# A change to a kernel

A Trainium2 kernel in raw Bass. Each change is traced through the code before it is run; then its result is given, and at the end why.

## The inputs

The reference program's inputs, by name, type and shape:

~~~text
x: float32 [128, 64, 128]
adj: float32 [128, 64, 64]
L0_gnn_W1: float32 [128, 64]
L0_gnn_b1: float32 [128]
L0_gnn_W2: float32 [128, 128]
L0_gnn_b2: float32 [128]
L0_gnn_Wa: float32 [128, 128]
L0_gnn_Wd1: float32 [128, 128]
L0_gnn_bd1: float32 [128]
L0_gnn_Wd2: float32 [128, 128]
L0_gnn_bd2: float32 [128]
L1_gnn_W: float32 [128, 128]
L1_gnn_b_lin: float32 [128]
L1_gnn_att_w1: float32 [128, 256]
L1_gnn_att_b1: float32 [128]
L1_gnn_att_w2: float32 [1, 128]
L1_gnn_att_b2: float32 [1]
L1_gnn_mlp_w1: float32 [128, 256]
L1_gnn_mlp_b1: float32 [128]
L1_gnn_mlp_w2: float32 [128, 128]
L1_gnn_mlp_b2: float32 [128]
L2_gnn_W: float32 [128, 128]
L2_gnn_b: float32 [128]
L3_gnn_W_msg: float32 [256, 128]
L3_gnn_W_upd: float32 [256, 128]
~~~

## The kernel

This version passes the check below.

~~~python
from contextlib import ExitStack
import concourse.bass as bass
import numpy as np
from concourse import mybir
F32 = mybir.dt.float32
I32 = mybir.dt.int32
ALU = mybir.AluOpType
ACT = mybir.ActivationFunctionType
AX = mybir.AxisListType.X
P = 128
GRAPHS, NODES = 128, 64
NG = 64
CUTOFF = 5.0
TILES = GRAPHS // 2
PAIRS = NODES * NODES
BANK = 512
GT = 8
GROUPS = TILES // GT
GB = GT * P // BANK
CHAINS = 8 // (2 * GB)
LN2 = float(np.log(2.0))
OFFSETS = np.linspace(0.0, CUTOFF, NG, dtype=np.float32)
COEFF = float(np.float32(-0.5) / ((OFFSETS[1] - OFFSETS[0]) * (OFFSETS[1] - OFFSETS[0])))
EXP_CAP = 2.0 ** 60
MIN_NORM = 1e-15
MAX_NORM = 1.0 - 0.004
ONE_LESS = 1.0 - 1e-7
SMALL_SQ = 1.0 / 64
LN_EPS = 1e-5
class Chain:
    def __init__(self, nc, sem, name, apart):
        self.nc, self.sem, self.done, self.apart = nc, sem(name), 0, apart
        self.signals = {"load": sem(name + "_load"), "store": sem(name + "_store")}
        self.signalled = {"load": 0, "store": 0}
        self.steps = None
    def step(self, engine, emit):
        if self.steps is not None:
            self.steps.append((engine, emit))
            return
        if self.done:
            engine.wait_ge(self.sem, self.done)
        emit().then_inc(self.sem, 1)
        self.done += 1
    def transfer(self, kind, pairs, wait=True):
        signal, sp = self.signals[kind], self.nc.sync
        self.signalled[kind] += 16 * len(pairs)
        upto = self.signalled[kind]
        def go():
            for dst, src in pairs:
                sp.dma_start(dst, src).then_inc(signal, 16)
            if wait:
                sp.wait_ge(signal, self.total(kind, upto))
                sp.sem_inc(self.apart, 1)
            return sp.nop()
        self.step(sp, go)
    def through(self, kind):
        signal, sp, upto = self.signals[kind], self.nc.sync, self.signalled[kind]
        def go():
            sp.wait_ge(signal, self.total(kind, upto))
            sp.sem_inc(self.apart, 1)
            return sp.nop()
        self.step(sp, go)
    def total(self, kind, upto):
        if self.steps is None:
            return upto
        return self.turn * (self.signalled[kind] - self.before[kind]) + upto
def loop_together(nc, turns, chains, body):
    with nc.Fori(0, turns) as turn:
        for n, c in enumerate(chains):
            c.turn, c.steps, c.before = turn, [], dict(c.signalled)
            body(turn, n)
        per = len(chains[0].steps)
        for k in range(per):
            for c in chains:
                engine, emit = c.steps[k]
                engine.wait_ge(c.sem, turn * per + (c.done + k))
                if engine is nc.sync:
                    engine.sem_inc(c.apart, 1)
                emit().then_inc(c.sem, 1)
    for c in chains:
        c.done += turns * per
        c.steps = None
        for kind in c.signalled:
            c.signalled[kind] = c.before[kind] + turns * (c.signalled[kind] - c.before[kind])
def build(nc, t, out):
    V, A, PE, GP, SP = nc.vector, nc.scalar, nc.tensor, nc.gpsimd, nc.sync
    ctx = ExitStack()
    with ctx:
        def sem(name):
            return ctx.enter_context(nc.semaphore(name))
        def sb(name, shape, dt=F32, where=ctx):
            return where.enter_context(nc.sbuf_tensor(name, shape, dt))
        def dram(name, shape):
            return nc.dram_tensor(name, shape, F32, kind="Internal").ap()
        PS = ctx.enter_context(nc.psum_tensor("PS", [P, 8, BANK], F32))
        def tiles(ap):
            return ap.rearrange("(t p) d -> p t d", p=P)
        x_in = tiles(t["x"].rearrange("b n d -> (b n) d"))
        x_out = tiles(out.rearrange("b n d -> (b n) d"))
        adj_pairs = t["adj"].rearrange("b i j -> b (i j)")
        adj_rows = tiles(t["adj"].rearrange("b i j -> (b i) j"))
        adjT_rows = tiles(t["adjT"].rearrange("b j i -> (b j) i"))
        adj_sq = dram("adj_sq", [GRAPHS, PAIRS])
        x1_d = dram("x1_d", [GRAPHS * NODES, P])
        h_d = dram("h_d", [GRAPHS * NODES, P])
        hw_d = dram("hw_d", [GRAPHS * NODES, P])
        hs_d = dram("hs_d", [GRAPHS * NODES, P])
        att_d = dram("att_d", [GRAPHS * NODES, NODES])
        apart = sem("apart")
        chains = [Chain(nc, sem, f"chain_{n}", apart) for n in range(CHAINS)]
        cur = [chains[0], 0]
        def v(emit): cur[0].step(V, emit)
        def a(emit): cur[0].step(A, emit)
        def pe(emit): cur[0].step(PE, emit)
        def gp(emit): cur[0].step(GP, emit)
        def together(body):
            def one(turn, n):
                cur[0], cur[1] = chains[n], n
                body(turn * CHAINS + n, n)
            loop_together(nc, GROUPS // CHAINS, chains, one)
            cur[0], cur[1] = chains[0], 0
        def load(pairs): cur[0].transfer("load", pairs)
        def store(pairs, wait=False): cur[0].transfer("store", pairs, wait)
        def stored(): cur[0].through("store")
        def const(name, shape):
            return sb(name, shape)
        W = {n: const("w_" + n, [P, P]) for n in
             ("WaT", "W2T", "Wd1T", "Wd2T", "WT", "Wm1LT", "Wm1RT", "Wm2T", "Wg", "Wmsg_s", "Wmsg_r", "Wub", "WsT", "WrT")}
        WrlT = const("WrlT", [P, 2 * P])
        W3 = const("W3", [P, 3 * P])
        W1pad = const("W1pad", [P, 2, P])
        w2sel = const("w2sel", [P, 64])
        cols = {n: const("c_" + n, [P, 1]) for n in
                ("b1", "b1l", "b2", "bd1", "bd1l", "att_b1", "mlp_b1", "att_w2", "att_b2", "off", "hb2")}
        rows = {n: const("r_" + n, [P, P]) for n in ("bd2", "hb", "mlp_b2", "L2_b")}
        ident = const("ident", [P, P])
        ones = const("ones", [P, NODES])
        big = sb("big", [P, TILES * P])
        rfT = big
        x2_all = const("x2_all", [P, TILES])
        cs_all = const("cs_all", [P, TILES])
        smalls = [const(f"small{n}", [P, 30, GT]) for n in range(CHAINS)]
        tmpc = const("tmpc", [P, 8])
        off_i = sb("off_i", [P, 1], I32)
        gp(lambda: GP.memset(ident[:], 0.0))
        gp(lambda: GP.affine_select(out=ident[:], in_=ident[:], compare_op=ALU.not_equal, fill=1.0,
                                    base=0, pattern=[[-1, P]], channel_multiplier=1))
        gp(lambda: GP.memset(ones[:], 1.0))
        gp(lambda: GP.memset(W1pad[:], 0.0))
        gp(lambda: GP.memset(w2sel[:], 0.0))
        gp(lambda: GP.iota(off_i[0:NG, :], [[0, 1]], base=0, channel_multiplier=1))
        gp(lambda: GP.iota(off_i[NG:P, :], [[0, 1]], base=0, channel_multiplier=1))
        def column(ap):
            return ap.rearrange("(p o) -> p o", o=1)
        def across(ap):
            return ap.rearrange("(o n) -> o n", o=1).broadcast_to([P, ap.shape[0]])
        load([
            (W["WaT"][:], t["WaT"]), (W["W2T"][:], t["W2T"]), (W["Wd1T"][:], t["Wd1T"]),
            (W["Wd2T"][:], t["Wd2T"]), (W["WT"][:], t["WT"]), (W["Wm2T"][:], t["Wm2T"]),
            (W["Wm1LT"][:], t["Wm1T"][0:P, :]), (W["Wm1RT"][:], t["Wm1T"][P:2 * P, :]),
            (W["Wg"][:], t["L2_gnn_W"]),
            (W["Wmsg_s"][:], t["L3_gnn_W_msg"][0:P, :]), (W["Wmsg_r"][:], t["L3_gnn_W_msg"][P:2 * P, :]),
            (W["Wub"][:], t["L3_gnn_W_upd"][P:2 * P, :]), (W3[:, P:2 * P], t["L3_gnn_W_upd"][0:P, :]),
            (WrlT[:, 0:P], t["WattT"][P:2 * P, :]), (WrlT[:, P:2 * P], t["WattT"][0:P, :]),
            (W1pad[0:NG, 0, :], t["W1T"]), (W1pad[NG:P, 1, :], t["W1T"]),
            (cols["b1"][:], column(t["L0_gnn_b1"])), (cols["b2"][:], column(t["L0_gnn_b2"])),
            (cols["bd1"][:], column(t["L0_gnn_bd1"])), (cols["att_b1"][:], column(t["L1_gnn_att_b1"])),
            (cols["mlp_b1"][:], column(t["L1_gnn_mlp_b1"])),
            (cols["att_w2"][:], t["L1_gnn_att_w2"].rearrange("o p -> p o")),
            (cols["att_b2"][:], across(t["L1_gnn_att_b2"])),
            (rows["bd2"][:], across(t["L0_gnn_bd2"])), (rows["hb"][:], across(t["L1_gnn_b_lin"])),
            (rows["mlp_b2"][:], across(t["L1_gnn_mlp_b2"])), (rows["L2_b"][:], across(t["L2_gnn_b"])),
        ])
        v(lambda: V.tensor_copy(w2sel[:, 32:33], cols["att_w2"][:]))
        v(lambda: V.tensor_copy(cols["off"][:], off_i[:]))
        v(lambda: V.tensor_scalar(cols["off"][:], cols["off"][:], -CUTOFF, 1.0 / (NG - 1), ALU.mult, ALU.mult))
        v(lambda: V.tensor_scalar(cols["b1l"][:], cols["b1"][:], -LN2, None, ALU.add))
        v(lambda: V.tensor_scalar(cols["bd1l"][:], cols["bd1"][:], -LN2, None, ALU.add))
        v(lambda: V.tensor_scalar(cols["att_b2"][:], cols["att_b2"][:], 0.5, None, ALU.mult))
        pe(lambda: PE.transpose(PS[:, 0, 0:P], W["Wmsg_s"][:], ident[:]))
        pe(lambda: PE.transpose(PS[:, 1, 0:P], W["Wmsg_r"][:], ident[:]))
        v(lambda: V.tensor_copy(W["WsT"][:], PS[:, 0, 0:P]))
        v(lambda: V.tensor_copy(W["WrT"][:], PS[:, 1, 0:P]))
        pe(lambda: PE.matmul(PS[:, 0, 0:P], W["WsT"][:], W["Wub"][:], start=True, stop=True))
        pe(lambda: PE.matmul(PS[:, 1, 0:P], W["WrT"][:], W["Wub"][:], start=True, stop=True))
        v(lambda: V.tensor_copy(W3[:, 0:P], PS[:, 0, 0:P]))
        v(lambda: V.tensor_copy(W3[:, 2 * P:3 * P], PS[:, 1, 0:P]))
        def ts(o, i, s1, op0, s2=None, op1=None):
            if op1 is None:
                v(lambda: V.tensor_scalar(o, i, s1, None, op0))
            else:
                v(lambda: V.tensor_scalar(o, i, s1, s2, op0, op1))
        def tt(o, x, y, op):
            v(lambda: V.tensor_tensor(o, x, y, op))
        def stt(o, x, s, y, op0, op1):
            v(lambda: V.scalar_tensor_tensor(o, x, s, y, op0, op1))
        def recip(o, i):
            v(lambda: V.reciprocal(o, i))
        def act(o, i, f, scale=1.0, bias=0.0):
            a(lambda: A.activation(o, i, f, bias=bias, scale=scale))
        def rsum(o, i):
            v(lambda: V.tensor_reduce(o, i, AX, ALU.add))
        def series(o, q):
            ts(o, q, 1.0 / 11, ALU.mult)
            for d in (9, 7, 5, 3):
                stt(o, o, 1.0 / d, q, ALU.add, ALU.mult)
            ts(o, o, 1.0, ALU.add)
        def artanh_over(o, q, z, ratio, m, w):
            act(w, ratio, ACT.Ln)
            ts(m, z, 0.1, ALU.max)
            recip(m, m)
            stt(w, w, 0.5, m, ALU.mult, ALU.mult)
            series(o, q)
            tt(w, w, o, ALU.subtract)
            ts(m, q, SMALL_SQ, ALU.is_ge)
            tt(w, w, m, ALU.mult)
            tt(o, o, w, ALU.add)
        def artanh(o, z, q, ratio, m, w):
            ts(m, z, -1.0, ALU.mult, 1.0, ALU.add)
            recip(m, m)
            stt(ratio, z, 1.0, m, ALU.add, ALU.mult)
            tt(q, z, z, ALU.mult)
            artanh_over(o, q, z, ratio, m, w)
            tt(o, o, z, ALU.mult)
        with ExitStack() as c0:
            sq = sb("sq0", [P, P], where=c0)
            tt(sq[:], rows["hb"][:], rows["hb"][:], ALU.mult)
            rsum(tmpc[:, 0:1], sq[:])
            act(tmpc[:, 1:2], tmpc[:, 0:1], ACT.Sqrt)
            ts(tmpc[:, 1:2], tmpc[:, 1:2], MIN_NORM, ALU.max)
            recip(tmpc[:, 2:3], tmpc[:, 1:2])
            act(tmpc[:, 3:4], tmpc[:, 1:2], ACT.Tanh)
            ts(tmpc[:, 3:4], tmpc[:, 3:4], MAX_NORM, ALU.min)
            tt(tmpc[:, 3:4], tmpc[:, 3:4], tmpc[:, 2:3], ALU.mult)
            ts(rows["hb"][:], rows["hb"][:], tmpc[:, 3:4], ALU.mult)
            tt(sq[:], rows["hb"][:], rows["hb"][:], ALU.mult)
            rsum(cols["hb2"][:], sq[:])
            ad = sb("ad", [P, PAIRS], where=c0)
            load([(ad[:], adj_pairs)])
            tt(ad[:], ad[:], ad[:], ALU.mult)
            store([(adj_sq, ad[:])], wait=True)
        def bc(col):
            return col.unsqueeze(2).broadcast_to([P, GT, P])
        def brow(row):
            return row[:].unsqueeze(1).broadcast_to([P, GT, P])
        def flat(buf):
            return buf[:].rearrange("p t d -> p (t d)")
        def S(n):
            return smalls[cur[1]][:, n, :]
        def place(n, width=P):
            first = (2 * cur[1] + n) * GB
            return PS[:, first:first + GB * width // P, :].rearrange("p b (t d) -> p (b t) d", d=width)
        def columns(n):
            return place(n).rearrange("p t d -> p (t d)")
        def norm_relu(X, XC, SQ, H, extra=None):
            rsum(S(0), X[:])
            ts(S(0), S(0), 1.0 / P, ALU.mult)
            tt(XC[:], X[:], bc(S(0)), ALU.subtract)
            squares(S(1), XC, SQ)
            ts(S(1), S(1), 1.0 / P, ALU.mult, LN_EPS, ALU.add)
            act(S(1), S(1), ACT.Sqrt)
            recip(S(1), S(1))
            if extra is not None:
                tt(S(1), S(1), extra, ALU.mult)
            stt(H[:], XC[:], 0.0, bc(S(1)), ALU.max, ALU.mult)
        def turn_tiles(SRC, n, DST):
            to = place(n)
            def go():
                for k in range(GT):
                    last = PE.transpose(to[:, k, :], SRC[:, k, :], ident[:])
                return last
            pe(go)
            act(flat(DST), columns(n), ACT.Copy)
        def wide(at, parts):
            to = columns(at)
            def go():
                for c in range(GB):
                    for n, (w, cols_of) in enumerate(parts):
                        last = PE.matmul(to[:, c * BANK:(c + 1) * BANK], w, cols_of(c),
                                         start=n == 0, stop=n == len(parts) - 1)
                return last
            pe(go)
        def half(buf):
            return lambda c: flat(buf)[:, c * BANK:(c + 1) * BANK]
        def per_tile(n, lhs, rhs, width=P):
            region = place(n, width)
            def go():
                for k in range(GT):
                    last = PE.matmul(region[:, k, :], lhs(k), rhs(k), start=True, stop=True)
                return last
            pe(go)
            return region
        def ssp(o, i, bias, bias_l):
            act(o, i, ACT.Exp, bias=bias)
            ts(o, o, EXP_CAP, ALU.min)
            act(o, o, ACT.Ln, scale=0.5, bias=half_col[:])
            stt(o, i, bias_l, o, ALU.add, ALU.max)
        half_col = const("half_col", [P, 1])
        v(lambda: V.memset(half_col[:], 0.5))
        def squares(o, X, SQ):
            act(SQ[:], X[:], ACT.Square)
            rsum(o, SQ[:])
        def gtt(o, x, y, op):
            gp(lambda: GP.tensor_tensor(o, x, y, op))
        def buffers(names, tag, where, width=P):
            return [[sb(f"{n}{tag}{c}", [P, GT, width], where=where) for n in names] for c in range(CHAINS)]
        with ExitStack() as c1:
            bufs = buffers(("X", "XC", "SQ", "H", "HT"), "1", c1)
            def prepare(g, n):
                X, XC, SQ, H, HT = bufs[n]
                load([(X[:], x_in[:, bass.ds(g * GT, GT), :])])
                norm_relu(X, XC, SQ, H)
                turn_tiles(H, 0, HT)
                wide(1, [(W["WaT"][:], half(HT))])
                act(rfT[:, bass.ds(g * (GT * P), GT * P)], columns(1), ACT.Copy)
            for c in chains[1:]:
                c.step(SP, lambda: SP.nop())
            together(prepare)
        nc.all_engine_barrier()
        yT = sb("yT", [P, TILES * P])
        with ExitStack() as c2:
            filter_stage(nc, c2, PS, apart, adj_pairs, adj_sq, rfT, yT, W1pad, W["W2T"], cols, half_col)
        nc.all_engine_barrier()
        U = big[:, 0:TILES * NODES].rearrange("p (t j) -> p t j", j=NODES)
        VT = big[:, TILES * NODES:].rearrange("p (t j) -> p t j", j=NODES)
        VP = sb("VP", [P, TILES, NODES])
        with ExitStack() as c3:
            bufs = buffers(("X", "XC", "SQ", "H", "HT", "MX"), "3", c3)
            pair_bufs = buffers(("y2", "a1", "den", "n1", "q", "z", "m", "w", "T", "oy"), "q", c3, NODES)
            def between(g, n):
                X, XC, SQ, H, HT, MX = bufs[n]
                y2, a1, den, n1, q, z, m, w, T, oy = (x[:] for x in pair_bufs[n])
                nodes = bass.ds(g * GT, GT)
                load([(X[:], x_in[:, nodes, :])])
                to = columns(0)
                pe(lambda: [PE.matmul(to[:, c * BANK:(c + 1) * BANK], W["Wd1T"][:],
                                      yT[:, bass.ds(g * (GT * P) + c * BANK, BANK)],
                                      start=True, stop=True) for c in range(GB)][-1])
                ssp(flat(HT), columns(0), cols["bd1"][:], cols["bd1l"][:])
                y3 = per_tile(1, lambda k: HT[:, k, :], lambda k: W["Wd2T"][:])
                tt(X[:], y3, X[:], ALU.add)
                gtt(X[:], X[:], brow(rows["bd2"]), ALU.add)
                store([(tiles(x1_d)[:, nodes, :], X[:])])
                norm_relu(X, XC, SQ, H)
                turn_tiles(H, 0, HT)
                squares(S(2), H, SQ)
                mx = per_tile(1, lambda k: HT[:, k, :], lambda k: W["WT"][:])
                act(MX[:], mx, ACT.Copy)
                squares(S(3), MX, SQ)
                gtt(SQ[:], MX[:], brow(rows["hb"]), ALU.mult)
                rsum(S(4), SQ[:])
                act(S(5), S(2), ACT.Sqrt)
                act(S(6), S(3), ACT.Sqrt)
                ts(S(5), S(5), MIN_NORM, ALU.max)
                ts(S(6), S(6), MIN_NORM, ALU.max)
                ts(S(7), S(5), ONE_LESS, ALU.min)
                artanh(S(8), S(7), S(9), S(10), S(11), S(12))
                recip(S(13), S(5))
                recip(S(14), S(6))
                tt(S(8), S(8), S(13), ALU.mult)
                tt(S(8), S(8), S(6), ALU.mult)
                act(S(8), S(8), ACT.Tanh)
                ts(S(8), S(8), MAX_NORM, ALU.min)
                tt(S(8), S(8), S(14), ALU.mult)
                tt(S(15), S(8), S(8), ALU.mult)
                tt(S(15), S(15), S(3), ALU.mult)
                tt(S(16), S(8), S(4), ALU.mult)
                ts(S(16), S(16), 2.0, ALU.mult, 1.0, ALU.add)
                stt(S(17), S(15), cols["hb2"][:], S(16), ALU.mult, ALU.add)
                ts(S(17), S(17), MIN_NORM, ALU.max)
                recip(S(17), S(17))
                stt(S(16), S(16), cols["hb2"][:], S(8), ALU.add, ALU.mult)
                tt(S(16), S(16), S(17), ALU.mult)
                ts(S(15), S(15), -1.0, ALU.mult, 1.0, ALU.add)
                tt(S(15), S(15), S(17), ALU.mult)
                tt(H[:], MX[:], bc(S(16)), ALU.mult)
                gtt(SQ[:], brow(rows["hb"]), bc(S(15)), ALU.mult)
                tt(H[:], H[:], SQ[:], ALU.add)
                squares(S(18), H, SQ)
                act(S(19), S(18), ACT.Sqrt)
                ts(S(19), S(19), MIN_NORM, ALU.max)
                recip(S(19), S(19))
                ts(S(19), S(19), MAX_NORM, ALU.mult, 1.0, ALU.min)
                tt(H[:], H[:], bc(S(19)), ALU.mult)
                squares(S(20), H, SQ)
                x2, x2_1 = S(20), S(21)
                v(lambda: V.tensor_copy(x2_all[:, nodes], x2))
                ts(x2_1, x2, -1.0, ALU.mult, 1.0, ALU.add)
                ts(S(22), x2, -2.0, ALU.mult, 1.0, ALU.add)
                tt(S(23), S(22), x2, ALU.add)
                tt(S(23), x2_1, S(23), ALU.subtract)
                tt(S(24), x2, x2, ALU.mult)
                tt(S(24), S(24), S(22), ALU.add)
                recip(S(24), S(24))
                tt(S(23), S(23), S(24), ALU.mult)
                tt(S(24), S(23), S(23), ALU.mult)
                tt(S(24), S(24), x2, ALU.mult)
                series(S(25), S(24))
                tt(S(25), S(25), S(23), ALU.mult)
                tt(S(25), S(25), x2_1, ALU.mult)
                cs = S(25)
                v(lambda: V.tensor_copy(cs_all[:, nodes], cs))
                turn_tiles(H, 0, HT)
                r = per_tile(0, lambda k: HT[:, k, :], lambda k: WrlT[:], 2 * P)
                act(XC[:], r[:, :, 0:P], ACT.Copy)
                tt(SQ[:], r[:, :, P:2 * P], bc(cs), ALU.mult)
                store([(tiles(h_d)[:, nodes, :], H[:]), (tiles(hw_d)[:, nodes, :], XC[:]),
                       (tiles(hs_d)[:, nodes, :], SQ[:])])
                act(MX[:], HT[:], ACT.Square)
                first = 2 * GB * cur[1]
                def dots():
                    for k in range(GT):
                        for b in range(2):
                            ri = slice(b * NODES, (b + 1) * NODES)
                            cj = slice(k * NODES, (k + 1) * NODES)
                            PE.matmul(PS[ri, first, cj], HT[:, k, ri], HT[:, k, ri], start=True, stop=True)
                            last = PE.matmul(PS[ri, first + 1, cj], ones[:], MX[:, k, ri], start=True, stop=True)
                    return last
                pe(dots)
                G = PS[:, first, 0:GT * NODES].rearrange("p (t j) -> p t j", j=NODES)
                Y2 = PS[:, first + 1, 0:GT * NODES].rearrange("p (t j) -> p t j", j=NODES)
                def of_i(col):
                    return col.unsqueeze(2).broadcast_to([P, GT, NODES])
                act(y2, Y2, ACT.Copy)
                ts(a1, G, -2.0, ALU.mult, 1.0, ALU.add)
                gtt(den, y2, of_i(x2), ALU.mult)
                ts(oy, y2, -1.0, ALU.mult, 1.0, ALU.add)
                tt(den, den, a1, ALU.add)
                ts(den, den, MIN_NORM, ALU.max)
                gtt(m, oy, of_i(x2_1), ALU.mult)
                stt(q, G, -2.0, y2, ALU.mult, ALU.add)
                tt(q, q, of_i(x2), ALU.add)
                tt(T, den, m, ALU.mult)
                recip(T, T)
                gtt(n1, a1, y2, ALU.add)
                tt(a1, T, m, ALU.mult)
                stt(q, q, 0.0, a1, ALU.max, ALU.mult)
                act(z, q, ACT.Sqrt)
                tt(m, T, den, ALU.mult)
                gtt(m, m, den, ALU.mult)
                stt(w, z, 1.0, m, ALU.add, ALU.mult)
                stt(w, z, 1.0, w, ALU.add, ALU.mult)
                artanh_over(T, q, z, w, m, w)
                tt(T, T, a1, ALU.mult)
                act(m, oy, ACT.Square)
                tt(VT[:, nodes, :], m, T, ALU.mult)
                gtt(m, T, of_i(x2_1), ALU.mult)
                tt(VP[:, nodes, :], m, of_i(x2_1), ALU.mult)
                stt(U[:, nodes, :], m, -1.0, n1, ALU.mult, ALU.mult)
                stored()
            together(between)
        nc.all_engine_barrier()
        with ExitStack() as c4:
            attend_stage(nc, c4, PS, apart, hw_d, hs_d, att_d, U, VT, w2sel, cols)
        nc.all_engine_barrier()
        with ExitStack() as c5:
            bufs = buffers(("X", "XC", "SQ", "H", "ST", "UU", "AV", "AB", "ABT"), "5", c5)
            pair_bufs = buffers(("at", "am"), "p", c5, NODES)
            for c in range(CHAINS):
                for buf in bufs[c][-3:]:
                    v(lambda buf=buf: V.memset(buf[:], 0.0))
            nc.all_engine_barrier()
            def two_blocks(buf):
                return [(slice(0, NODES), buf[0:NODES, :, 0:NODES]), (slice(NODES, P), buf[NODES:P, :, NODES:P])]
            def finish(g, n):
                X, XC, SQ, H, ST, UU, AV, AB, ABT = bufs[n]
                at, am = pair_bufs[n]
                nodes = bass.ds(g * GT, GT)
                stored()
                load([(X[:], tiles(x1_d)[:, nodes, :]), (H[:], tiles(h_d)[:, nodes, :]),
                      (at[:], tiles(att_d)[:, nodes, :]), (am[:], adj_rows[:, nodes, :])]
                     + [(blk, adj_rows[r, nodes, :]) for r, blk in two_blocks(AB)]
                     + [(blk, adjT_rows[r, nodes, :]) for r, blk in two_blocks(ABT)])
                ts(at[:], at[:], 0.5, ALU.mult, 0.5, ALU.add)
                gtt(am[:], am[:], at[:], ALU.mult)
                tt(at[:], am[:], U[:, nodes, :], ALU.mult)
                rsum(S(0), at[:])
                for r, blk in two_blocks(AV):
                    tt(blk, am[r, :, :], VP[r, nodes, :], ALU.mult)
                small = smalls[cur[1]]
                v(lambda: [V.scalar_tensor_tensor(AV[:, k, :], ident[:], small[:, 0, k:k + 1], AV[:, k, :],
                                                  ALU.mult, ALU.add) for k in range(GT)][-1])
                turn_tiles(AV, 0, XC)
                sup = per_tile(1, lambda k: H[:, k, :], lambda k: XC[:, k, :])
                act(ST[:], sup, ACT.Copy)
                tt(UU[:], H[:], bc(cs_all[:, nodes]), ALU.mult)
                turn_tiles(UU, 0, SQ)
                wide(1, [(W["Wm1LT"][:], half(SQ)), (W["Wm1RT"][:], half(ST))])
                act(flat(ST), columns(1), ACT.Silu, bias=cols["mlp_b1"][:])
                gtt(UU[:], UU[:], brow(rows["mlp_b2"]), ALU.add)
                z2 = per_tile(0, lambda k: ST[:, k, :], lambda k: W["Wm2T"][:])
                tt(UU[:], z2, UU[:], ALU.add)
                squares(S(1), UU, SQ)
                gtt(SQ[:], H[:], UU[:], ALU.mult)
                rsum(S(2), SQ[:])
                x2 = S(3)
                v(lambda: V.tensor_copy(x2, x2_all[:, nodes]))
                ts(S(4), S(3), -1.0, ALU.mult, 1.0, ALU.add)
                act(S(5), S(1), ACT.Sqrt)
                ts(S(5), S(5), MIN_NORM, ALU.max)
                ts(S(6), S(4), MIN_NORM, ALU.max)
                recip(S(6), S(6))
                tt(S(6), S(6), S(5), ALU.mult)
                act(S(6), S(6), ACT.Tanh)
                recip(S(7), S(5))
                tt(S(6), S(6), S(7), ALU.mult)
                tt(S(8), S(6), S(6), ALU.mult)
                tt(S(8), S(8), S(1), ALU.mult)
                tt(S(9), S(6), S(2), ALU.mult)
                ts(S(9), S(9), 2.0, ALU.mult, 1.0, ALU.add)
                tt(S(10), S(8), S(3), ALU.mult)
                tt(S(10), S(10), S(9), ALU.add)
                ts(S(10), S(10), MIN_NORM, ALU.max)
                recip(S(10), S(10))
                tt(S(9), S(9), S(8), ALU.add)
                tt(S(9), S(9), S(10), ALU.mult)
                tt(S(4), S(4), S(6), ALU.mult)
                tt(S(4), S(4), S(10), ALU.mult)
                gtt(UU[:], UU[:], bc(S(4)), ALU.mult)
                tt(H[:], H[:], bc(S(9)), ALU.mult)
                tt(H[:], H[:], UU[:], ALU.add)
                squares(S(11), H, SQ)
                act(S(12), S(11), ACT.Sqrt)
                ts(S(13), S(12), MIN_NORM, ALU.max)
                recip(S(14), S(13))
                ts(S(14), S(14), MAX_NORM, ALU.mult, 1.0, ALU.min)
                tt(S(15), S(13), S(14), ALU.mult)
                ts(S(15), S(15), MIN_NORM, ALU.max)
                ts(S(16), S(15), ONE_LESS, ALU.min)
                artanh(S(17), S(16), S(18), S(19), S(20), S(21))
                recip(S(15), S(15))
                tt(S(17), S(17), S(15), ALU.mult)
                tt(S(17), S(17), S(14), ALU.mult)
                tt(H[:], H[:], bc(S(17)), ALU.mult)
                act(H[:], H[:], ACT.Silu)
                squares(S(22), H, SQ)
                act(S(23), S(22), ACT.Sqrt)
                ts(S(23), S(23), MIN_NORM, ALU.max)
                recip(S(24), S(23))
                act(S(23), S(23), ACT.Tanh)
                ts(S(23), S(23), MAX_NORM, ALU.min)
                tt(S(23), S(23), S(24), ALU.mult)
                tt(H[:], H[:], bc(S(23)), ALU.mult)
                tt(X[:], X[:], H[:], ALU.add)
                rsum(S(25), AB[:])
                ts(S(25), S(25), 1e-8, ALU.add)
                act(S(25), S(25), ACT.Sqrt)
                recip(S(25), S(25))
                norm_relu(X, XC, SQ, H, extra=S(25))
                sup = per_tile(0, lambda k: H[:, k, :], lambda k: ABT[:, k, :])
                act(ST[:], sup, ACT.Copy)
                y = per_tile(1, lambda k: ST[:, k, :], lambda k: W["Wg"][:])
                gtt(X[:], X[:], brow(rows["L2_b"]), ALU.add)
                tt(SQ[:], y, bc(S(25)), ALU.mult)
                tt(X[:], X[:], SQ[:], ALU.add)
                norm_relu(X, XC, SQ, H)
                turn_tiles(H, 0, UU)
                rsum(S(26), ABT[:])
                ts(S(27), S(26), 0.0, ALU.is_gt)
                ts(S(26), S(26), 1.0, ALU.max)
                recip(S(26), S(26))
                tt(S(26), S(26), S(27), ALU.mult)
                y = per_tile(0, lambda k: UU[:, k, :], lambda k: W3[:, 0:2 * P], 2 * P)
                act(XC[:], y[:, :, 0:P], ACT.Copy)
                tt(X[:], y[:, :, P:2 * P], X[:], ALU.add)
                y = per_tile(0, lambda k: UU[:, k, :], lambda k: W3[:, 2 * P:3 * P])
                tt(SQ[:], y, bc(S(27)), ALU.mult)
                gtt(X[:], X[:], SQ[:], ALU.add)
                y = per_tile(1, lambda k: AB[:, k, :], lambda k: XC[:, k, :])
                tt(SQ[:], y, bc(S(26)), ALU.mult)
                tt(X[:], X[:], SQ[:], ALU.add)
                store([(x_out[:, nodes, :], X[:])])
            together(finish)
            for c in chains:
                SP.wait_ge(c.signals["store"], c.signalled["store"])
        nc.all_engine_barrier()
CHUNK = 1024
SLOTS = 8
HALF = PAIRS // 2
N_CHUNKS = TILES * SLOTS
def pipeline(engine, slot, lag):
    for k in range(SLOTS):
        slot(0, k)
    with engine.Fori(1, TILES) as tile:
        for k in range(SLOTS):
            slot(tile, k)
    for k in range(lag):
        slot(TILES, k)
def lagged(tile, k, lag):
    k -= lag
    if k < 0:
        tile, k = tile - 1, k + SLOTS
    if isinstance(tile, int) and not 0 <= tile < TILES:
        return None
    return tile, k
def filter_stage(nc, own, PS, apart, adj_pairs, adj_sq, rfT, yT, W1pad, W2T, cols, half_col):
    V, A, PE, GP, SP = nc.vector, nc.scalar, nc.tensor, nc.gpsimd, nc.sync
    def sem(name):
        return own.enter_context(nc.semaphore(name))
    def sb(name, shape):
        return own.enter_context(nc.sbuf_tensor(name, shape, F32))
    E = [sb(f"f_adj{h}", [P, HALF]) for h in range(2)]
    G = [sb(f"f_gauss{h}", [P, HALF]) for h in range(2)]
    A2 = [[sb(f"f_sq{h}{b}", [P, HALF]) for b in range(2)] for h in range(2)]
    EX = [sb(f"f_ex{n}", [P, CHUNK]) for n in range(2)]
    Hs = [sb(f"f_h{n}", [P, CHUNK]) for n in range(2)]
    GATE = [sb(f"f_gate{n}", [P, CHUNK]) for n in range(2)]
    PR = [sb(f"f_prod{n}", [P, CHUNK]) for n in range(2)]
    HP = [sb(f"f_half{n}", [P, CHUNK // 2]) for n in range(2)]
    PIECE = BANK
    def pre(n):
        return PS[:, 2 * n:2 * n + 2, :].rearrange("p b n -> p (b n)")
    def post(n):
        return PS[:, 4 + 2 * n:6 + 2 * n, :].rearrange("p b n -> p (b n)")
    s_adj = [sem(f"s_adj{h}") for h in range(2)]
    s_sq = [[sem(f"s_sq{h}{b}") for b in range(2)] for h in range(2)]
    s_diff, s_gauss = sem("s_diff"), sem("s_gauss")
    s_pre, s_exp, s_cap, s_ln, s_ssp = sem("s_pre"), sem("s_exp"), sem("s_cap"), sem("s_ln"), sem("s_ssp")
    s_post, s_gate, s_prod, s_half, s_sum = sem("s_post"), sem("s_gate"), sem("s_prod"), sem("s_half"), sem("s_sum")
    def done(engine, s, tile, k, ahead):
        count = tile * SLOTS + (k + ahead)
        if isinstance(count, int) and count <= 0:
            return
        engine.wait_ge(s, count)
    def parts(k):
        return k // 4, (k // 2) % 2, k % 2
    def load_half(tile, h):
        done(SP, s_gauss, tile, 4 * h, -4)
        for b in range(2):
            row = adj_pairs[bass.ds(tile * 2 + b, 1), h * HALF:(h + 1) * HALF]
            SP.dma_start(E[h][b * NG:(b + 1) * NG, :], row.broadcast_to([NG, HALF])).then_inc(s_adj[h], 16)
    def load_squares(tile, h):
        for b in range(2):
            done(SP, s_gate, tile, 4 * h + 2 * b, -6)
            row = adj_sq[bass.ds(tile * 2 + b, 1), h * HALF:(h + 1) * HALF]
            SP.dma_start(A2[h][b][:], row.broadcast_to([P, HALF])).then_inc(s_sq[h][b], 16)
    for h in range(2):
        load_half(0, h)
        load_squares(0, h)
    with SP.Fori(1, TILES) as tile:
        for h in range(2):
            load_half(tile, h)
            load_squares(tile, h)
    def act_slot(tile, k):
        at = lagged(tile, k, 5)
        if at:
            t_, k_ = at
            done(A, s_cap, t_, k_, 1)
            A.activation(EX[k_ % 2][:], EX[k_ % 2][:], ACT.Ln, bias=half_col[:], scale=0.5).then_inc(s_ln, 1)
        at = lagged(tile, k, 4)
        if at:
            t_, k_ = at
            done(A, s_pre, t_, k_, 1)
            done(A, s_ssp, t_, k_, -1)
            A.activation(EX[k_ % 2][:], pre(k_ % 2), ACT.Exp, bias=cols["b1"][:]).then_inc(s_exp, 1)
        at = lagged(tile, k, 0)
        if at:
            h, r = k // 4, k % 4
            piece = slice(r * PIECE, (r + 1) * PIECE)
            if r == 0:
                A.wait_ge(s_adj[h], tile * 32 + 32)
                done(A, s_pre, tile, 4 * h, -4)
            A.activation(E[h][:, piece], E[h][:, piece], ACT.Square, bias=cols["off"][:]).then_inc(s_diff, 1)
            done(A, s_diff, tile, k, 1)
            A.activation(G[h][:, piece], E[h][:, piece], ACT.Exp, scale=COEFF).then_inc(s_gauss, 1)
    A.preload_act_table_set("natural_log_exp_and_others")
    pipeline(A, act_slot, 5)
    def pe_slot(tile, k):
        at = lagged(tile, k, 4)
        if at:
            t_, k_ = at
            h, b, c = parts(k_)
            done(PE, s_gauss, t_, 4 * h, 2 * c + 2)
            done(PE, s_ssp, t_, k_, -1)
            for n in range(2):
                last = PE.matmul(PS[:, 2 * (k_ % 2) + n, :], W1pad[:, b, :],
                                 G[h][:, c * CHUNK + n * BANK:c * CHUNK + (n + 1) * BANK], start=True, stop=True)
            last.then_inc(s_pre, 1)
        at = lagged(tile, k, 6)
        if at:
            t_, k_ = at
            done(PE, s_ssp, t_, k_, 1)
            done(PE, s_prod, t_, k_, -1)
            for n in range(2):
                last = PE.matmul(PS[:, 4 + 2 * (k_ % 2) + n, :], W2T[:],
                                 Hs[k_ % 2][:, n * BANK:(n + 1) * BANK], start=True, stop=True)
            last.then_inc(s_post, 1)
    pipeline(PE, pe_slot, 6)
    def i_major(ap):
        return ap.rearrange("p (i j) -> p i j", j=NODES)
    def gp_slot(tile, k):
        at = lagged(tile, k, 6)
        if at:
            t_, k_ = at
            h, b, c = parts(k_)
            GP.wait_ge(s_sq[h][b], t_ * 16 + 16)
            done(GP, s_prod, t_, k_, -1)
            GP.sem_inc(apart, 1)
            rf = rfT[:, bass.ds(t_ * P + b * NODES, NODES)].unsqueeze(1).broadcast_to([P, CHUNK // NODES, NODES])
            GP.tensor_tensor(i_major(GATE[k_ % 2][:]), rf, i_major(A2[h][b][:, c * CHUNK:(c + 1) * CHUNK]),
                             ALU.mult).then_inc(s_gate, 1)
        at = lagged(tile, k, 7)
        if at:
            t_, k_ = at
            done(GP, s_prod, t_, k_, 1)
            done(GP, s_sum, t_, k_, -1)
            product = i_major(PR[k_ % 2][:])
            GP.tensor_tensor(HP[k_ % 2][:].rearrange("p (i j) -> p i j", j=NODES // 2), product[:, :, 0:NODES // 2],
                             product[:, :, NODES // 2:], ALU.add).then_inc(s_half, 1)
    pipeline(GP, gp_slot, 7)
    def dve_slot(tile, k):
        at = lagged(tile, k, 5)
        if at:
            t_, k_ = at
            done(V, s_exp, t_, k_, 1)
            V.tensor_scalar(EX[k_ % 2][:], EX[k_ % 2][:], EXP_CAP, None, ALU.min).then_inc(s_cap, 1)
        at = lagged(tile, k, 7)
        if at:
            t_, k_ = at
            h, b, c = parts(k_)
            done(V, s_post, t_, k_, 1)
            done(V, s_gate, t_, k_, 1)
            done(V, s_half, t_, k_, -1)
            V.scalar_tensor_tensor(PR[k_ % 2][:], post(k_ % 2), cols["b2"][:], GATE[k_ % 2][:],
                                   ALU.add, ALU.mult).then_inc(s_prod, 1)
        at = lagged(tile, k, 5)
        if at:
            t_, k_ = at
            done(V, s_ln, t_, k_, 1)
            done(V, s_post, t_, k_, -1)
            V.scalar_tensor_tensor(Hs[k_ % 2][:], pre(k_ % 2), cols["b1l"][:], EX[k_ % 2][:],
                                   ALU.add, ALU.max).then_inc(s_ssp, 1)
        at = lagged(tile, k, 8)
        if at:
            t_, k_ = at
            h, b, c = parts(k_)
            done(V, s_half, t_, k_, 1)
            first = b * NODES + h * (NODES // 2) + c * (CHUNK // NODES)
            V.tensor_reduce(yT[:, bass.ds(t_ * P + first, CHUNK // NODES)],
                            HP[k_ % 2][:].rearrange("p (i j) -> p i j", j=NODES // 2), AX, ALU.add).then_inc(s_sum, 1)
    pipeline(V, dve_slot, 8)
DT = 8
DOT_GROUPS = TILES // DT
def attend_stage(nc, own, PS, apart, hw_d, hs_d, att_d, U, VT, w2sel, cols):
    V, A, PE, GP, SP = nc.vector, nc.scalar, nc.tensor, nc.gpsimd, nc.sync
    def sem(name):
        return own.enter_context(nc.semaphore(name))
    def sb(name, shape):
        return own.enter_context(nc.sbuf_tensor(name, shape, F32))
    Q = [sb(f"a_q{b}", [P, PAIRS]) for b in range(2)]
    QV, QU = sb("a_qv", [P, PAIRS]), sb("a_qu", [P, PAIRS])
    ST = [sb(f"a_w{b}", [P, P]) for b in range(2)]
    SI = [sb(f"a_silu{n}", [P, CHUNK]) for n in range(2)]
    W2 = [sb(f"a_w2{b}", [P, 2, 32]) for b in range(2)]
    ATT = sb("a_att", [P, BANK])
    VS, US = sb("a_vs", [P, NODES]), sb("a_us", [P, NODES])
    Z = 7
    att_out = att_d.rearrange("(g m q i) j -> g q m (i j)", g=DOT_GROUPS, q=4, i=BANK // NODES)
    s_w = [sem(f"s_w{b}") for b in range(2)]
    s_ones, s_v, s_u, s_q = sem("s_ones"), sem("s_v"), sem("s_u"), sem("s_q")
    s_vs, s_us = sem("s_vs"), sem("s_us")
    s_sel, s_first, s_silu, s_dot = sem("s_sel"), sem("s_first"), sem("s_silu"), sem("s_dot")
    s_tanh, s_out = sem("s_tanh"), sem("s_out")
    SILU_0, DOT_0, TANH_0, OUT_0, FIRST_0 = 2, 5, 1, 1, 5
    A.nop().then_inc(s_silu, SILU_0)
    PE.nop().then_inc(s_dot, DOT_0)
    PE.nop().then_inc(s_first, FIRST_0)
    A.nop().then_inc(s_tanh, TANH_0)
    SP.nop().then_inc(s_out, OUT_0)
    def rows_of(b):
        return slice(b * NODES, (b + 1) * NODES)
    def before(engine, s, count):
        if not isinstance(count, int) or count > 0:
            engine.wait_ge(s, count)
    def first_and_rest(engine, body):
        body(0)
        with engine.Fori(1, TILES) as tile:
            body(tile)
    def sp_tile(tile):
        for b in range(2):
            before(SP, s_first, (tile - 1) * 8 + (4 * b + 4 + FIRST_0))
            row = bass.ds(tile * P + b * NODES, NODES)
            SP.dma_start(ST[b][rows_of(b), :], hw_d[row, :]).then_inc(s_w[b], 16)
            SP.dma_start(ST[b][rows_of(1 - b), :], hs_d[row, :]).then_inc(s_w[b], 16)
    first_and_rest(SP, sp_tile)
    def by_pair(ap):
        return ap.rearrange("p (i j) -> p i j", j=NODES)
    square = [NODES, NODES, NODES]
    for b in range(2):
        GP.memset(Q[b][rows_of(1 - b), :], 1.0).then_inc(s_ones, 1)
    GP.wait_ge(s_ones, 2)
    for b in range(2):
        o = by_pair(Q[b][rows_of(1 - b), :])
        GP.affine_select(out=o, in_=o, compare_op=ALU.is_equal, fill=0.0, base=0,
                         pattern=[[-1, NODES], [0, NODES]], channel_multiplier=1).then_inc(s_ones, 1)
    def gp_tile(tile):
        for b in range(2):
            r = rows_of(b)
            before(GP, s_v, (tile - 1) * 2 + (b + 1))
            before(GP, s_u, (tile - 1) * 2 + (b + 1))
            GP.sem_inc(apart, 1)
            GP.tensor_copy(VS[r, :], VT[r, bass.ds(tile, 1), :].rearrange("p o i -> p (o i)")).then_inc(s_vs, 1)
            GP.tensor_copy(US[r, :], U[r, bass.ds(tile, 1), :].rearrange("p o j -> p (o j)")).then_inc(s_us, 1)
            before(GP, s_q, (tile - 1) * 2 + (b + 1))
            GP.wait_ge(s_vs, tile * 2 + (b + 1))
            GP.sem_inc(apart, 1)
            GP.affine_select(out=by_pair(QV[r, :]), in_=VS[r, :].unsqueeze(2).broadcast_to(square),
                             compare_op=ALU.is_equal, fill=0.0, base=0,
                             pattern=[[0, NODES], [-1, NODES]], channel_multiplier=1).then_inc(s_v, 1)
            GP.wait_ge(s_us, tile * 2 + (b + 1))
            GP.sem_inc(apart, 1)
            GP.affine_select(out=by_pair(QU[r, :]), in_=US[r, :].unsqueeze(1).broadcast_to(square),
                             compare_op=ALU.is_equal, fill=0.0, base=0,
                             pattern=[[-1, NODES], [0, NODES]], channel_multiplier=1).then_inc(s_u, 1)
    first_and_rest(GP, gp_tile)
    with V.Fori(0, DOT_GROUPS) as g:
        with V.Fori(0, DT) as tl:
            for b in range(2):
                r = rows_of(b)
                graphs = g * (2 * DT) + tl * 2 + (b + 1)
                V.wait_ge(s_v, graphs)
                V.wait_ge(s_u, graphs)
                V.wait_ge(s_first, g * (8 * DT) + tl * 8 + (4 * b + 4 - 8 + FIRST_0))
                V.tensor_tensor(Q[b][r, :], QV[r, :], QU[r, :], ALU.add).then_inc(s_q, 1)
                V.wait_ge(s_dot, g * (8 * DT) + tl * 8 + (4 * b + 4 - 8 + DOT_0))
                V.sem_inc(apart, 1)
                for c in range(2):
                    last = V.tensor_copy(W2[b][:, c, :], w2sel[:, bass.ds(32 - 2 * b - c - tl * 4, 32)])
                last.then_inc(s_sel, 1)
    def pe_slot(g, tl, k):
        n = g * (8 * DT) + (tl * 8 + k)
        if not isinstance(tl, int) or tl < DT:
            b, c = k // 4, k % 4
            if c == 0:
                PE.wait_ge(s_q, g * (2 * DT) + (tl * 2 + (b + 1)))
                PE.wait_ge(s_w[b], g * (32 * DT) + (tl * 32 + 32))
            PE.wait_ge(s_silu, n + (-1 + SILU_0))
            for m in range(2):
                last = PE.matmul(PS[:, 2 * (k % 2) + m, :], ST[b][:],
                                 Q[b][:, c * CHUNK + m * BANK:c * CHUNK + (m + 1) * BANK], start=True, stop=True)
            last.then_inc(s_first, 1)
        if isinstance(tl, int) and tl == 0 and k == 0:
            return
        tl, k = (tl, k - 1) if k else (tl - 1, 7)
        b, c = k // 4, k % 4
        head = isinstance(tl, int) and tl == 0 and k < 2
        if head and k == 0:
            PE.wait_ge(s_tanh, g + TANH_0)
        if c == 0:
            PE.wait_ge(s_sel, g * (2 * DT) + (tl * 2 + (b + 1)))
        PE.wait_ge(s_silu, n + (0 + SILU_0))
        for m in range(2):
            q = (2 * c + m) % 4
            last = PE.matmul(PS[32 * q:32 * q + 32, Z, :], W2[b][:, (2 * c + m) // 4, :],
                             SI[k % 2][:, m * BANK:(m + 1) * BANK], start=head, stop=True, skip_group_check=True)
        last.then_inc(s_dot, 1)
    PE.wait_ge(s_ones, 4)
    with PE.Fori(0, DOT_GROUPS) as g:
        for k in range(8):
            pe_slot(g, 0, k)
        with PE.Fori(1, DT) as tl:
            for k in range(8):
                pe_slot(g, tl, k)
        pe_slot(g, DT, 0)
    with A.Fori(0, DOT_GROUPS) as g:
        with A.Fori(0, DT) as tl:
            for k in range(8):
                n = g * (8 * DT) + tl * 8 + k
                A.wait_ge(s_first, n + (1 + FIRST_0))
                A.wait_ge(s_dot, n + (-1 + DOT_0))
                pre = PS[:, 2 * (k % 2):2 * (k % 2) + 2, :].rearrange("p b n -> p (b n)")
                A.activation(SI[k % 2][:], pre, ACT.Silu, bias=cols["att_b1"][:]).then_inc(s_silu, 1)
        A.wait_ge(s_dot, g * (8 * DT) + (8 * DT + DOT_0))
        A.wait_ge(s_out, g * 64 + OUT_0)
        A.activation(ATT[:], PS[:, Z, :], ACT.Tanh, scale=0.5, bias=cols["att_b2"][:]).then_inc(s_tanh, 1)
        A.wait_ge(s_tanh, g + (1 + TANH_0))
        for q in range(4):
            A.dma_start(att_out[bass.ds(g, 1), q, :, :].rearrange("o m n -> (o m) n"),
                        ATT[32 * q:32 * q + 32, :]).then_inc(s_out, 16)
    SP.wait_ge(s_out, DOT_GROUPS * 64 + OUT_0)
def kernel(**inputs):
    import numpy as _np
    import concourse.bacc as _bacc
    from concourse import mybir as _mybir
    from concourse.bass_utils import run_bass_kernel_spmd as _run
    turned = {"adj": "adjT", "L0_gnn_W1": "W1T", "L0_gnn_W2": "W2T", "L0_gnn_Wa": "WaT", "L0_gnn_Wd1": "Wd1T",
              "L0_gnn_Wd2": "Wd2T", "L1_gnn_W": "WT", "L1_gnn_att_w1": "WattT", "L1_gnn_mlp_w1": "Wm1T",
              "L1_gnn_mlp_w2": "Wm2T"}
    straight = ["x", "adj", "L0_gnn_b1", "L0_gnn_b2", "L0_gnn_bd1", "L0_gnn_bd2", "L1_gnn_b_lin",
                "L1_gnn_att_b1", "L1_gnn_att_w2", "L1_gnn_att_b2", "L1_gnn_mlp_b1", "L1_gnn_mlp_b2",
                "L2_gnn_W", "L2_gnn_b", "L3_gnn_W_msg", "L3_gnn_W_upd"]
    arrays = {n: _np.ascontiguousarray(inputs[n]) for n in straight}
    for n, name in turned.items():
        arrays[name] = _np.ascontiguousarray(_np.swapaxes(_np.asarray(inputs[n]), -1, -2))
    nc = _bacc.Bacc("TRN2", target_bir_lowering=False, num_devices=1)
    t = {n: nc.dram_tensor("in_" + n, a.shape, _mybir.dt.from_np(a.dtype), kind="ExternalInput").ap()
         for n, a in arrays.items()}
    out = nc.dram_tensor("out_x", arrays["x"].shape, _mybir.dt.float32, kind="ExternalOutput").ap()
    build(nc, t, out)
    r = _run(nc, [{"in_" + n: a for n, a in arrays.items()}], core_ids=[0])
    return r.results[0]["out_x"]
~~~

## The check

Each version is built for the chip and then run in the instruction-level simulator with its race detector on. The run must end, and the outputs must be finite and agree with the reference within bounds. A version can fail by a data race, a semaphore race, a deadlock, NaN or inf, wrong values, a read of memory that it has not written, or a refusal by the build. The simulator fills memory that was never written with NaN and refuses most reads of bytes that still belong to an earlier tile. The race detector takes semaphore waits and drains, with what follows from them, as order. Queue order serves between TensorE's matmuls and transposes, except in the row-tile case below; on another engine it does not order a compute instruction's write after an earlier compute instruction's read, whatever the distance. It also counts as data races, when nothing orders them, two engines on one PSUM bank and 32-partition quadrant, reads included; two matmuls from different row tiles of one tiling mode into one bank and quadrant; and two Pool instructions in which different Q7 cores both read or both write the same 16 partitions, the cores being counted from each operand's start partition. A wait on an engine's compute instruction covers its earlier compute instructions. Most reads of SBUF or PSUM bytes last written under another tensor's name are refused, padding included.

## Change 1, to the kernel above

~~~diff
--- before.py
+++ after.py
@@ -14,7 +14,7 @@
 TILES = GRAPHS // 2
 PAIRS = NODES * NODES
 BANK = 512
-GT = 8
+GT = 4
 GROUPS = TILES // GT
 GB = GT * P // BANK
 CHAINS = 8 // (2 * GB)
@@ -28,60 +28,78 @@
 SMALL_SQ = 1.0 / 64
 LN_EPS = 1e-5
 class Chain:
-    def __init__(self, nc, sem, name, apart):
-        self.nc, self.sem, self.done, self.apart = nc, sem(name), 0, apart
+    def __init__(self, nc, sem, name, apart, by):
+        self.nc, self.sem, self.done, self.apart, self.by = nc, sem(name), 0, apart, by
         self.signals = {"load": sem(name + "_load"), "store": sem(name + "_store")}
         self.signalled = {"load": 0, "store": 0}
+        self.through_first = []
         self.steps = None
     def step(self, engine, emit):
+        first, self.through_first = self.through_first, []
         if self.steps is not None:
-            self.steps.append((engine, emit))
+            self.steps.append((engine, emit, first))
             return
         if self.done:
-            engine.wait_ge(self.sem, self.done)
-        emit().then_inc(self.sem, 1)
+            engine.wait_ge(self.sem, self.done * self.by)
+        for kind, upto in first:
+            engine.wait_ge(self.signals[kind], upto)
+        emit().then_inc(self.sem, self.by)
         self.done += 1
     def transfer(self, kind, pairs, wait=True):
         signal, sp = self.signals[kind], self.nc.sync
-        self.signalled[kind] += 16 * len(pairs)
-        upto = self.signalled[kind]
         def go():
             for dst, src in pairs:
                 sp.dma_start(dst, src).then_inc(signal, 16)
-            if wait:
-                sp.wait_ge(signal, self.total(kind, upto))
-                sp.sem_inc(self.apart, 1)
             return sp.nop()
         self.step(sp, go)
+        self.signalled[kind] += 16 * len(pairs)
+        if wait:
+            self.through(kind)
     def through(self, kind):
-        signal, sp, upto = self.signals[kind], self.nc.sync, self.signalled[kind]
-        def go():
-            sp.wait_ge(signal, self.total(kind, upto))
-            sp.sem_inc(self.apart, 1)
-            return sp.nop()
-        self.step(sp, go)
-    def total(self, kind, upto):
-        if self.steps is None:
-            return upto
-        return self.turn * (self.signalled[kind] - self.before[kind]) + upto
+        self.through_first.append((kind, self.signalled[kind]))
+    def write(self, body, turn, n):
+        before = dict(self.signalled)
+        self.steps = []
+        body(turn, n)
+        steps, self.steps = self.steps, None
+        self.per_turn = {kind: self.signalled[kind] - before[kind] for kind in before}
+        self.signalled = before
+        return steps
+    def emit_step(self, steps, turn, k):
+        engine, emit, first = steps[k]
+        engine.wait_ge(self.sem, turn * (len(steps) * self.by) + (self.done + k) * self.by)
+        for kind, upto in first:
+            if engine is self.nc.sync:
+                engine.sem_inc(self.apart, 1)
+            engine.wait_ge(self.signals[kind], turn * self.per_turn[kind] + upto)
+        if engine is self.nc.sync:
+            engine.sem_inc(self.apart, 1)
+        emit().then_inc(self.sem, self.by)
 def loop_together(nc, turns, chains, body):
-    with nc.Fori(0, turns) as turn:
-        for n, c in enumerate(chains):
-            c.turn, c.steps, c.before = turn, [], dict(c.signalled)
-            body(turn, n)
-        per = len(chains[0].steps)
-        for k in range(per):
-            for c in chains:
-                engine, emit = c.steps[k]
-                engine.wait_ge(c.sem, turn * per + (c.done + k))
-                if engine is nc.sync:
-                    engine.sem_inc(c.apart, 1)
-                emit().then_inc(c.sem, 1)
+    ahead, behind = range(len(chains) // 2), range(len(chains) // 2, len(chains))
+    def together(first, second):
+        lists = []
+        for numbers, turn, late in (first, second):
+            for n in numbers:
+                steps = chains[n].write(body, turn, n)
+                mid = len(steps) // 2
+                lists.append((chains[n], steps, turn, range(mid, len(steps)) if late else range(mid)))
+        for k in range(max(len(r) for *_, r in lists)):
+            for c, steps, turn, r in lists:
+                if k < len(r):
+                    c.emit_step(steps, turn, r[k])
+        return len(steps)
+    none = ((), 0, False)
+    together((ahead, 0, False), none)
+    with nc.Fori(0, turns - 1) as turn:
+        together((ahead, turn, True), (behind, turn, False))
+        together((ahead, turn + 1, False), (behind, turn, True))
+    together((ahead, turns - 1, True), (behind, turns - 1, False))
+    per = together((behind, turns - 1, True), none)
     for c in chains:
         c.done += turns * per
-        c.steps = None
         for kind in c.signalled:
-            c.signalled[kind] = c.before[kind] + turns * (c.signalled[kind] - c.before[kind])
+            c.signalled[kind] += turns * c.per_turn[kind]
 def build(nc, t, out):
     V, A, PE, GP, SP = nc.vector, nc.scalar, nc.tensor, nc.gpsimd, nc.sync
     ctx = ExitStack()
@@ -107,7 +125,7 @@
         hs_d = dram("hs_d", [GRAPHS * NODES, P])
         att_d = dram("att_d", [GRAPHS * NODES, NODES])
         apart = sem("apart")
-        chains = [Chain(nc, sem, f"chain_{n}", apart) for n in range(CHAINS)]
+        chains = [Chain(nc, sem, f"chain_{n}", apart, 1 + n // (CHAINS // 2)) for n in range(CHAINS)]
         cur = [chains[0], 0]
         def v(emit): cur[0].step(V, emit)
         def a(emit): cur[0].step(A, emit)
@@ -119,6 +137,8 @@
                 body(turn * CHAINS + n, n)
             loop_together(nc, GROUPS // CHAINS, chains, one)
             cur[0], cur[1] = chains[0], 0
+            for c in chains:
+                SP.wait_ge(c.signals["store"], c.signalled["store"])
         def load(pairs): cur[0].transfer("load", pairs)
         def store(pairs, wait=False): cur[0].transfer("store", pairs, wait)
         def stored(): cur[0].through("store")
@@ -331,6 +351,7 @@
                 X, XC, SQ, H, HT, MX = bufs[n]
                 y2, a1, den, n1, q, z, m, w, T, oy = (x[:] for x in pair_bufs[n])
                 nodes = bass.ds(g * GT, GT)
+                stored()
                 load([(X[:], x_in[:, nodes, :])])
                 to = columns(0)
                 pe(lambda: [PE.matmul(to[:, c * BANK:(c + 1) * BANK], W["Wd1T"][:],
@@ -447,7 +468,6 @@
                 gtt(m, T, of_i(x2_1), ALU.mult)
                 tt(VP[:, nodes, :], m, of_i(x2_1), ALU.mult)
                 stt(U[:, nodes, :], m, -1.0, n1, ALU.mult, ALU.mult)
-                stored()
             together(between)
         nc.all_engine_barrier()
         with ExitStack() as c4:
@@ -571,8 +591,6 @@
                 tt(X[:], X[:], SQ[:], ALU.add)
                 store([(x_out[:, nodes, :], X[:])])
             together(finish)
-            for c in chains:
-                SP.wait_ge(c.signals["store"], c.signalled["store"])
         nc.all_engine_barrier()
 CHUNK = 1024
 SLOTS = 8
~~~

### Trace

1. Hunks in order.
 - `GT = 4`: GROUPS = 64/4 = 16, GB = 4*128/512 = 1, CHAINS = 8/2 = 4, so `together` runs 16/4 = 4 turns. Group buffers, `smalls` and PSUM places change.
 - `Chain`: gains `by` (semaphore step) and `through_first`. A transfer's wait moves from SP to the next step's engine. New `write` and `emit_step`; `total` goes.
 - `loop_together`: chains 0,1 run half a body ahead of chains 2,3, with peeled ends.
 - `chains`: `by` = 1 + n // 2, giving 1, 1, 2, 2.
 - `together`: SP waits for every chain's `store` signal afterwards.
 - `between`: `stored()` moves from last to first.
 - `finish`: the SP waits after its loop go, now inside `together`.

2. Space and PSUM. A `[P, GT, P]` buffer is 4*128*4 = 2 KiB instead of 4 KiB, and there are 4 chains instead of 2, so totals stay. `smalls` halves per chain and doubles in number. In `place`, first = 2*chain + n, so chain 3 has banks 6 and 7. Width 256 gives `GB * width // P` = 2 banks with two tiles each, which is 4 tiles = GT, and it is called only with n = 0. Chain 3 then covers 6 and 7 exactly. `dots` uses banks 2*chain and 2*chain+1, columns 0 to 255. No two chains share a bank. `wide` makes one 512-column matmul. The filter and attention stages do not use GT.

3. Loop coverage. `ahead` = 0,1 and `behind` = 2,3. Before the loop: first half of ahead, turn 0. Trip 0: late half of ahead turn 0 with first half of behind turn 0, then first half of ahead turn 1 with late half of behind turn 0. Trip 1 repeats one turn on. Trip 2 ends with ahead turn 3's first half and behind turn 2's late half. After it: ahead late 3 with behind first 3, then behind late 3. Every chain runs turns 0 to 3, each half once. Groups `turn * 4 + n` reach 15, and `ds(60, 4)` ends at tile 64.

4. Chain counts. The setup nop leaves done = 1 on chains 1 to 3; for chains 2,3 the semaphore is 2. Step k of turn t waits for t*len*by + (done+k)*by. For chain 2, turn 0, step 0 that is 2, met by the nop; step 1 waits for 4. With L steps, turn 1 step 0 waits for 2L+2, the value after L more increments of 2. The late half begins at `mid` with the same formula. Afterwards `done += turns * per` holds for every chain, since all bodies have one length. Only one increment of a chain is ever outstanding.
 Is a step of 2 legal on a compute instruction? The Trainium skill's quick reference puts compute semaphores at increments of 1. The printed `A.nop().then_inc(s_silu, SILU_0)` adds 2 and PE nops add 5, but those are nops, not tensor_tensor or matmul. The programming notes say compute semaphores can, not must, increment by 1. This stays a small open risk of a build refusal.

5. Can the queues deadlock? Each step depends only on its own chain's earlier step and earlier DMAs. All engines' instructions are emitted from one sequence in which those predecessors come first, in every half. No cycle exists.

6. The load wait. `transfer` issues the DMAs, its nop increments the chain, and `through("load")` attaches the total to the next step. In `prepare` that is V's `rsum(S(0), X[:])`; in `finish`, V's `ts(at[:]...)`; in `between`, the PE matmul over yT. There X's first reader is V's `tt(X[:], y3, X[:])`, a later chain step, so PE's wait reaches it through chain waits. At turn t the threshold is t*per_turn + upto. `write` reads upto with the signal counted from its base and then restores `signalled`, so turn 1 of `prepare` in chain 2 waits for 16+16 = 32. Correct. The next load on that signal is issued only after chain steps that follow the wait, so increments of two turns never mix.

7. Setup's waits. The constants' load is waited for by V's w2sel copy, and `load([(ad...)])` by V's `tt(ad...)`. `store([(adj_sq, ad[:])], wait=True)` no longer stops SP. The next chain 0 step is V's half_col memset, which takes the wait for 16.
 Chains 1 to 3 are not tied to chain 0, and their "1" buffers may lie where `ad` was. Could chain 1's X load overwrite `ad` while the store still reads it? At k = 0 the list holds chain 0 first: SP waits for chain_0 at its current done, which includes the memset, which waited for the store. Chain 1's load comes behind that wait on SP's queue, and chains 2,3 later still. Their compute steps follow their loads. This closes. half_col itself may lie over `ad`, and its memset carries the wait.

8. Stores. In `between`, X is stored, then H, XC and SQ. After the first store X is only read until the next load. After the second, the steps write MX, small columns and the pair buffers, never H, XC or SQ. `stored()` now precedes `load`, so the load step on SP first waits for the previous turn's 64: for chain 3, turn 1, 1*64 + 0. That guards X by SP's wait, and H, XC and SQ by the chain. For `finish`, each turn adds 16 to a base of 256 (272 on chain 0), and the first wait is that base. x1_d, h_d, hw_d and hs_d are read after `together`'s SP waits and a barrier, so DRAM data is landed.

9. Zero waits. On chains 1 to 3 `between`'s first store wait is for 0, both as a literal and as `turn * 64 + 0`, and SP waits for 0 after `prepare`. In the passing code the chains and the attention stage steer clear of zero with nops and offsets. Would it be refused? The Bass memcpy example waits for `i*32` with i = 0, so the value is permitted. As to a semaphore race, that store signal's later increments come from DMAs issued by SP itself after the wait. They are ordered behind it.

10. Late binding. Bodies run several times while the emitted lambdas run afterwards, with `cur` at another chain. `to`, `region`, `first`, `small`, `nodes` and every `S(n)` are taken while the body runs. No lambda reads `cur` late. `per_turn` is set by `write` before `emit_step` uses it, and no body ends with a pending `through_first`, since `between` ends in `stt` and `finish` in an unwaited store.

11. Shared data between skewed chains. rfT, yT, U, VT, VP, x2_all and cs_all are written and read at each group's own tiles. U and VT reuse `big` only after the filter stage's barrier. The DMA wait on PE before the dynamic yT slice has no `apart` increment, while SP's paired waits have one; attention's V and PE steps also stack register waits without one, though before static operands. How the builder merges waits is not printed, so this leaves some risk.

12. Weighing. Counting, banks, buffer reuse and store ordering all hold. The riskiest new access is chain 1's first X load over the former `ad`, closed by SP's chain_0 wait at k = 0, behind the memset that carries the store wait. What remains is builder acceptance of increments of 2 and of two register waits before a dynamic matmul. The forecast is a pass.

Verdict before the run: it passes the check (chance of passing: 75 in 100).

### Result

The version passed the check.

## Why change 1 passed

A near version deadlocked:

~~~text
DeadlockException: Deadlock detected!
simulate(): machine quiescent with 8 timeline(s) still parked — deadlock:
  Core 0: SP waits for an instruction of its own.
  The program has branches, so an instruction said to be still to come may never run.
  Core 0: SP is stuck at I-3024 (EventSemaphore, just before kernel.py:52): chain_0_store (Sem103) is 80 and must be >= 144. SP I-2400 (DMACopy, kernel.py:52) adds 16 on each pass of its loop, and SP is stuck in that loop at I-3024; 8 more instructions would add to it.
[cut]
~~~

From that version to this one (the hunks that bear on the fault; 6 others are left out):

~~~diff
--- before.py
+++ after.py
@@ -68,10 +68,12 @@
     def emit_step(self, steps, turn, k):
         engine, emit, first = steps[k]
-        engine.wait_ge(self.sem, turn * len(steps) + (self.done + k))
-        for kind, upto, _ in first:
+        engine.wait_ge(self.sem, turn * (len(steps) * self.by) + (self.done + k) * self.by)
+        for kind, upto in first:
+            if engine is self.nc.sync:
+                engine.sem_inc(self.apart, 1)
             engine.wait_ge(self.signals[kind], turn * self.per_turn[kind] + upto)
         if engine is self.nc.sync:
             engine.sem_inc(self.apart, 1)
-        emit().then_inc(self.sem, 1)
+        emit().then_inc(self.sem, self.by)
 def loop_together(nc, turns, chains, body):
     ahead, behind = range(len(chains) // 2), range(len(chains) // 2, len(chains))
@@ -348,4 +352,5 @@
                 y2, a1, den, n1, q, z, m, w, T, oy = (x[:] for x in pair_bufs[n])
                 nodes = bass.ds(g * GT, GT)
+                stored()
                 load([(X[:], x_in[:, nodes, :])])
                 to = columns(0)
@@ -464,5 +469,4 @@
                 tt(VP[:, nodes, :], m, of_i(x2_1), ALU.mult)
                 stt(U[:, nodes, :], m, -1.0, n1, ALU.mult, ALU.mult)
-                stored()
             together(between)
         nc.all_engine_barrier()
~~~

The version holds because every `through` is consumed in the same pass of the body that recorded it. `write` rolls `signalled` back but does not clear `through_first`. `emit_step` adds `turn * self.per_turn[kind]` using the turn of the step that carries the wait. These two rules of the code decide the case.

For chain 0, `signals["store"]` stands at 16 before `between`, from the `adj_sq` store. Each turn adds 4 * 16 = 64. With `stored()` before `load`, the recorded `upto` is 16, so turn 1 waits for 64 + 16 = 80, exactly what turn 0 leaves.

The near version ended the body with `stored()`. It recorded 16 + 64 = 80 with no step left to take it. Each later `write` therefore gave it to its first step, the SP load. At turn 1 that step waited for 64 + 80 = 144, while the stores able to supply the last 64 came behind it on SP. The message shows this: `chain_0_store` "is 80 and must be >= 144", with SP waiting for an instruction of its own.

In the kernel before the change the final `stored()` was harmless. `through` made its own SP step there, evaluated with that same turn.

The trace in hindsight. The forecast was right. Step 10 decided it ("no body ends with a pending `through_first`"), together with step 8, whose threshold puts `stored()` before `load` at the previous turn's total. Two details are false, without effect on the forecast. Step 2 says that `wide` makes one 512-column matmul, but in `finish` it is given two parts and makes two, accumulated in the same bank. Step 8 lists small columns among what is written after `between`'s second store; no small column is written there, while `VT`, `VP` and `U` are. Its point, that H, XC and SQ are left alone, holds. Step 12 named the former `ad` space as the riskiest access; the near run shows the carried store wait was the delicate place. The pass settles, for build and simulator, the doubts of steps 4, 9 and 11: compute increments of 2, waits for 0, and register waits before the dynamic `yT` operand. Step 11 rested on unprinted builder behaviour, and step 4 left its doubt open. A chip run is not run.

To carry over. When a wait is recorded now and attached to the next step of a body written once per turn, check that no body ends with one pending. Recompute its threshold with the turn of the step that really carries it.
